# Edge-filter layer, windowed path: message and ReLU intermediates kept in PSUM, with the TensorE and VectorE stage order rearranged

A Trainium2 kernel in raw Bass, reviewed for correctness before it was run.

## The reference

~~~python
import numpy as np
import jax
import jax.numpy as jnp
def _softmax(x, axis=-1):
    return jax.nn.softmax(x, axis=axis)
def _gelu(x):
    return jax.nn.gelu(x, approximate=True)
def _silu(x):
    return jax.nn.silu(x)
def _sigmoid(x):
    return jax.nn.sigmoid(x)
def _layernorm(x, axis=-1, eps=1e-05):
    m = jnp.mean(x, axis=axis, keepdims=True)
    v = jnp.var(x, axis=axis, keepdims=True)
    return (x - m) / jnp.sqrt(v + eps)
def _scatter_add(tgt, idx, src, axis=0):
    return tgt.at[idx].add(src)
def _segment_sum(src, seg, n):
    return jax.ops.segment_sum(src, seg, n)
kernel_name = 'mk_gnn_resnorm_d2_gnn_r8_122367'
def setup_inputs(seed: int=0):
    np.random.seed(seed)
    _w = jnp.asarray
    def _rec_inputs():
        import jax
        import jax.numpy as jnp
        _gk = jax.random.key(seed)
        x = -0.0003713 + 1 * jax.random.normal(jax.random.fold_in(_gk, 1), (12500, 128), jnp.float32)
        _s = jax.random.randint(jax.random.fold_in(_gk, 2), (200000,), 0, 12500, jnp.int32)
        _d = jax.random.randint(jax.random.fold_in(_gk, 3), (200000,), 0, 12500, jnp.int32)
        _loop = jnp.arange(12500, dtype=jnp.int32)
        src = jnp.concatenate([_s, _d, _loop])
        dst = jnp.concatenate([_d, _s, _loop])
        _o = jnp.argsort(dst, stable=True)
        src = src[_o]
        dst = dst[_o]
        edge_attr_32 = jax.random.uniform(jax.random.fold_in(_gk, 11), (412500, 32), jnp.float32, 0.0, 1)
        edge_weight = jax.random.uniform(jax.random.fold_in(_gk, 13), (412500,), jnp.float32, 0.0, 0.999999)
        return (x, src, dst, edge_attr_32, edge_weight)
    x, src, dst, edge_attr_32, edge_weight = _rec_inputs()
    def _L0_gnn_setup():
        import jax, jax.numpy as jnp
        import numpy as np
        LOG2 = float(np.log(2.0))
        def ssp(v):
            return jax.nn.softplus(v) - jnp.asarray(LOG2, v.dtype)
        key = jax.random.key(seed)
        ks = jax.random.split(key, 16)
        N, B, F, R, P = (12500, 128, 64, 32, 200000)
        inp = {'x': jax.random.normal(ks[0], (N, B), jnp.float32), 'f_ij': jax.random.uniform(ks[1], (P, R), jnp.float32), 'rcut_ij': jax.random.uniform(ks[2], (P,), jnp.float32), 'pairlist': jax.random.randint(ks[3], (2, P), 0, N, jnp.int64), 'w_in': jax.random.normal(ks[4], (B, F), jnp.float32) * (1.0 / np.sqrt(B)), 'b_in': jnp.zeros((F,), jnp.float32), 'w_f1': jax.random.normal(ks[5], (R, F), jnp.float32) * (1.0 / np.sqrt(R)), 'b_f1': jnp.zeros((F,), jnp.float32), 'w_f2': jax.random.normal(ks[6], (F, F), jnp.float32) * (1.0 / np.sqrt(F)), 'b_f2': jnp.zeros((F,), jnp.float32), 'w_o1': jax.random.normal(ks[7], (F, B), jnp.float32) * (1.0 / np.sqrt(F)), 'b_o1': jnp.zeros((B,), jnp.float32), 'w_o2': jax.random.normal(ks[8], (B, B), jnp.float32) * (1.0 / np.sqrt(B)), 'b_o2': jnp.zeros((B,), jnp.float32)}
        return inp
    _L0_gnn_all = _L0_gnn_setup()
    _L0_gnn_in = {k: v for k, v in _L0_gnn_all.items() if k in ('w_in', 'b_in', 'w_f1', 'b_f1', 'w_f2', 'b_f2', 'w_o1', 'b_o1', 'w_o2', 'b_o2')}
    del _L0_gnn_all
    def _L1_gnn_setup():
        import jax, jax.numpy as jnp
        import numpy as np
        N_NODES = 12500
        N_EDGES = 400000
        D_IN = 128
        D_OUT = 128
        BN_EPS = 1e-05
        key = jax.random.key(seed)
        k1, k2, k3, k4 = jax.random.split(key, 4)
        x = jax.random.normal(k1, (N_NODES, D_IN), dtype=jnp.float32)
        edge_index = jax.random.randint(k2, (2, N_EDGES), 0, N_NODES, dtype=jnp.int64)
        W = jax.random.normal(k3, (D_IN, D_OUT), dtype=jnp.float32) / np.sqrt(D_IN)
        b = jnp.zeros((D_OUT,), dtype=jnp.float32)
        gamma = jnp.ones((D_OUT,), dtype=jnp.float32)
        beta = jnp.zeros((D_OUT,), dtype=jnp.float32)
        return {'x': x, 'edge_index': edge_index, 'W': W, 'b': b, 'gamma': gamma, 'beta': beta}
    _L1_gnn_all = _L1_gnn_setup()
    _L1_gnn_in = {k: v for k, v in _L1_gnn_all.items() if k in ('W', 'b', 'gamma', 'beta')}
    del _L1_gnn_all
    return {'x': x, 'src': src, 'dst': dst, 'edge_attr_32': edge_attr_32, 'edge_weight': edge_weight, 'L0_gnn_w_in': _L0_gnn_in['w_in'], 'L0_gnn_b_in': _L0_gnn_in['b_in'], 'L0_gnn_w_f1': _L0_gnn_in['w_f1'], 'L0_gnn_b_f1': _L0_gnn_in['b_f1'], 'L0_gnn_w_f2': _L0_gnn_in['w_f2'], 'L0_gnn_b_f2': _L0_gnn_in['b_f2'], 'L0_gnn_w_o1': _L0_gnn_in['w_o1'], 'L0_gnn_b_o1': _L0_gnn_in['b_o1'], 'L0_gnn_w_o2': _L0_gnn_in['w_o2'], 'L0_gnn_b_o2': _L0_gnn_in['b_o2'], 'L1_gnn_W': _L1_gnn_in['W'], 'L1_gnn_b': _L1_gnn_in['b'], 'L1_gnn_gamma': _L1_gnn_in['gamma'], 'L1_gnn_beta': _L1_gnn_in['beta']}
def reference(x, src, dst, edge_attr_32, edge_weight, L0_gnn_w_in, L0_gnn_b_in, L0_gnn_w_f1, L0_gnn_b_f1, L0_gnn_w_f2, L0_gnn_b_f2, L0_gnn_w_o1, L0_gnn_b_o1, L0_gnn_w_o2, L0_gnn_b_o2, L1_gnn_W, L1_gnn_b, L1_gnn_gamma, L1_gnn_beta):
    import jax
    import jax.numpy as jnp
    def _L0_gnn_ref(x, f_ij, rcut_ij, pairlist, w_in, b_in, w_f1, b_f1, w_f2, b_f2, w_o1, b_o1, w_o2, b_o2):
        import jax, jax.numpy as jnp
        import numpy as np
        LOG2 = float(np.log(2.0))
        def ssp(v):
            return jax.nn.softplus(v) - jnp.asarray(LOG2, v.dtype)
        n_atoms = x.shape[0]
        h = x @ w_in + b_in
        Wij = ssp(f_ij @ w_f1 + b_f1) @ w_f2 + b_f2
        Wij = Wij * rcut_ij[:, None]
        idx_i, idx_j = (pairlist[0], pairlist[1])
        x_ij = h[idx_j] * Wij
        agg = jax.ops.segment_sum(x_ij, idx_i, num_segments=n_atoms)
        out = ssp(agg @ w_o1 + b_o1) @ w_o2 + b_o2
        return out
    def _L1_gnn_ref(x, edge_index, W, b, gamma, beta):
        import jax, jax.numpy as jnp
        import numpy as np
        N_NODES = 12500
        N_EDGES = 400000
        D_IN = 128
        D_OUT = 128
        BN_EPS = 1e-05
        N = x.shape[0]
        xw = x @ W
        loop = jnp.arange(N, dtype=edge_index.dtype)
        src = jnp.concatenate([edge_index[0], loop])
        dst = jnp.concatenate([edge_index[1], loop])
        deg = jax.ops.segment_sum(jnp.ones_like(dst, dtype=xw.dtype), dst, num_segments=N)
        dinv = jnp.where(deg > 0, jax.lax.rsqrt(deg), 0.0)
        norm = dinv[src] * dinv[dst]
        msg = xw[src] * norm[:, None]
        out = jax.ops.segment_sum(msg, dst, num_segments=N) + b
        mean = jnp.mean(out, axis=0)
        var = jnp.mean((out - mean) ** 2, axis=0)
        out = (out - mean) * jax.lax.rsqrt(var + BN_EPS) * gamma + beta
        return jax.nn.relu(out)
    edge_index = jnp.stack([src, dst])
    x = _layernorm(x + _L0_gnn_ref(x, edge_attr_32, edge_weight, edge_index, L0_gnn_w_in, L0_gnn_b_in, L0_gnn_w_f1, L0_gnn_b_f1, L0_gnn_w_f2, L0_gnn_b_f2, L0_gnn_w_o1, L0_gnn_b_o1, L0_gnn_w_o2, L0_gnn_b_o2), axis=-1)
    x = _layernorm(x + _L1_gnn_ref(x, edge_index, L1_gnn_W, L1_gnn_b, L1_gnn_gamma, L1_gnn_beta), axis=-1)
    return x
_drawn_inputs = setup_inputs
def setup_inputs(seed=0):
    import zlib
    import numpy as np
    out = dict(_drawn_inputs(seed))
    spreads = {'L0_gnn_b_in': (0.0, 0.1),
     'L0_gnn_b_f1': (0.0, 0.1),
     'L0_gnn_b_f2': (0.0, 0.1),
     'L0_gnn_b_o1': (0.0, 0.1),
     'L0_gnn_b_o2': (0.0, 0.1),
     'L1_gnn_b': (0.0, 0.1),
     'L1_gnn_gamma': (1.0, 0.2),
     'L1_gnn_beta': (0.0, 0.1)}
    factors = {}
    for name, (base, spread) in spreads.items():
        noise = np.random.default_rng([zlib.crc32(name.encode()), seed]).standard_normal(out[name].shape)
        drawn = base * np.exp(spread * noise) if base else spread * noise
        out[name] = jnp.asarray(drawn.astype(out[name].dtype))
    for name, factor in factors.items():
        out[name] = (out[name] * factor).astype(out[name].dtype)
    return out
~~~

## The kernel before

This version passed the check below.

Parts that the change does not touch are left out, as marked.

~~~python
from contextlib import ExitStack
import concourse.bass as bass
from concourse import mybir
F32 = mybir.dt.float32
BF16 = mybir.dt.bfloat16
I32 = mybir.dt.int32
U32 = mybir.dt.uint32
F16 = mybir.dt.float16
ALU = mybir.AluOpType
ACT = mybir.ActivationFunctionType
AX = mybir.AxisListType
P = 128
N, E = 12500, 412500
D, F, R = 128, 64, 32
J = 8
GE = J * P
G = -(-E // GE)
SEEN = G * GE - E
GC = -(-G // P)
GPAD = 416
PAD_NODE = N
TRASH = N + 1
NT = 99 * P
K = 4
NP, NC = 125, 100
B = 4
NB = NC // B
BW = B * NP
LN_EPS = BN_EPS = 1e-5
ZERO_COLS = 1056
ZEROED = 48
BIG = 33084
WORK = 11808
HI = -(-(N + 1) // P)
HALF = HI // 2
CHUNK = 512
TILES = CHUNK // P
SLOTS = 20
GB = 3
CB = GB * GE // CHUNK
NBT = 67
DENSE = NBT * GB
KP = 3
NPG = G - DENSE
KEEN = NPG - KP * NBT
FIRST = ((-10, 9), (-6, 7), (0, 7), (2, 8))
SIDE = SLOTS // 2
SHIFT = 512 - HALF
NBK = HI
BT = 36
BROWS = BT * P
FULL = 3840
HOLE = BROWS - FULL
LAST = FULL // HOLE + 1
PUT = (4 + LAST) // 2
EARLY, LATER = 6, 9
SEG = (13, 8)
SEG_AT = (0, 13 * P)
REST_AT = sum(SEG) * P
REST = BT - sum(SEG)
SEG_FROM = (201, 299)
WIDE = 112
X_USED = 5858
MROW = 3 * F + 2
HA, HB = 13, 8
HG = 32
HN = 13
HPADS = (HG * HN - G) * GE
# ... lines 69 to 104 left out
INPUTS = {"x": "x", "src": "src", "dst": "dst", "edge_attr": "edge_attr_32", "edge_weight": "edge_weight",
# ... lines 106 to 109 left out
class Memory:
    def __init__(self, nc, ctx):
        def sb(name, shape, dt=F32):
            return ctx.enter_context(nc.sbuf_tensor(name, shape, dt))
        self.h_tab = nc.dram_tensor("h_tab", [NT, F], F32)
        self.h_parts = nc.dram_tensor("h_parts", [NT, 3 * F], BF16)
        self.y_tab = nc.dram_tensor("y_tab", [NT, D], F32)
        self.y_parts = nc.dram_tensor("y_parts", [NT, 3 * D], BF16)
        self.x1_tab = nc.dram_tensor("x1_tab", [N, D], F32)
        self.agg_tab = [nc.dram_tensor(f"agg_tab{k}", [NT, F], F32) for k in range(K)]
        self.agg_sum = nc.dram_tensor("agg_sum", [NT, F], F32)
        self.agg_parts = nc.dram_tensor("agg_parts", [NBK * P, 2 * F], F32)
        self.msg_tab = nc.dram_tensor("msg_tab", [NBK * BROWS, MROW], BF16)
        self.out_tab = [nc.dram_tensor(f"out_tab{k}", [NT, D], F32) for k in range(K)]
        self.src_hl = nc.dram_tensor("src_hl", [GC * P, 2, GE], BF16)
        self.dst_hl = nc.dram_tensor("dst_hl", [GC * P, 2, GE], BF16)
        self.deg_tab = nc.dram_tensor("deg_tab", [2, NT], F32)
        self.dinv_tab = nc.dram_tensor("dinv_tab", [N], F32)
# ... lines 128 to 138 left out
        self.ps = ctx.enter_context(nc.psum_tensor("ps", [P, 8, 512], F32))
# ... lines 140 to 192 left out
        self.scattered = [ctx.enter_context(nc.semaphore(f"rows_scattered{s}")) for s in range(2)]
        self.agg_added = [ctx.enter_context(nc.semaphore(f"agg_added{k}")) for k in range(K)]
        self.out_added = [ctx.enter_context(nc.semaphore(f"out_added{k}")) for k in range(K)]
# ... lines 196 to 210 left out
def setup_stages(nc, m, io):
# ... lines 212 to 216 left out
    cols = {"src": m.srcF, "dst": m.dstF}
    rows = {"src": m.src_hl, "dst": m.dst_hl}
    hi_i = work[:, 0:1024].bitcast(I32)
    lo_i = work[:, 1024:2048].bitcast(I32)
# ... lines 221 to 268 left out
    with ExitStack() as ctx:
        def sem(name):
            sems.append(nc.alloc_semaphore(name="setup_" + name))
# ... lines 272 to 293 left out
        NW = 13
        hp_rows = m.h_parts[0:N, :].rearrange("(p c) d -> p (c d)", p=NP)
        @block.sync
        def _(sp):
# ... lines 298 to 310 left out
            for n in range(2 * GC):
                name, c = ("src", "dst")[n // GC], n % GC
                sp.wait_ge(s_hl, n + 1)
                sp.dma_start(rows[name][c * P:(c + 1) * P, :, :], hl[n % 2]).then_inc(s_hlst[n % 2], 16)
            sp.wait_ge(s_x, 32)
            sp.wait_ge(s_hlst[0], 16 * GC)
# ... lines 317 to 705 left out
        alone(g)
def filter_layer(nc, m, io):
    sems = filter_stages(nc, m, io)
    nc.clear_and_free_semaphores(sems)
    nc.all_engine_barrier()
def filter_stages(nc, m, io):
    ps, work = m.ps, m.work
    def slots(at, width, n=2):
        return [work[:, at + width * s:at + width * s + width] for s in range(n)]
    attr = slots(0, J * R)
    weight = slots(512, J)
    hwin = [v.bitcast(BF16) for v in slots(528, 3 * F // 2)]
    drow = [v[0:2, :].bitcast(BF16) for v in slots(720, GE // 2)]
    attrT = work[:, 1744:2000]
    log1p = work[:, 2000:2512]
    relu = work[:, 2512:3024]
    hid = slots(3024, 512)
    pick = [v.bitcast(BF16) for v in slots(4048, J * P // 2)]
    weighed = work[:, 5072:5584]
    hot = work[:, 5584:5584 + NBK * J // 2].bitcast(BF16).rearrange("p (h j) -> p h j", j=J)
    msg = work[:, 7664:8176]
    row = [v.bitcast(BF16).rearrange("p (j c) -> p j c", j=J) for v in slots(8176, J * MROW // 2)]
    far = work[:, 9728:10240].bitcast(BF16)
    tile_hot = m.spare[:, 0:NBK]
    prod = work[:, 10240:10240 + NBK * J].rearrange("p (h j) -> p h j", j=J)
    digit = work[:, 11024:11024 + NBK * J // 2].bitcast(BF16).rearrange("p (h j) -> p h j", j=J)
    lower = work[:, 11416:11544]
    sidx = [v.bitcast(U32) for v in slots(11544, J)]
    rank = slots(11560, J)
    count = slots(11576, 1)
    degrow = m.arena[0:1, :]
    seg = [m.xs_wide[:, SEG[0] * MROW // 2 * t:SEG[0] * MROW // 2 * (t + 1)].bitcast(BF16).rearrange("p (r c) -> p r c", c=MROW)
           for t in range(2)]
    seg_hot = m.xs_wide[:, 2522:2522 + P * SEG[0] // 2].bitcast(BF16)
    seg_low = m.xs_wide[:, 3354:3362].bitcast(BF16)
    seg_small = m.xs_wide[:, 3362:3362 + F]
# ... lines 742 to 770 left out
    first = work[:, 11776:11776 + J]
    dst_i = work[:, 2592:2592 + J].bitcast(I32)
    lo_i = work[:, 2600:2600 + J].bitcast(I32)
    hi_i = work[:, 2608:2608 + J].bitcast(I32)
    lo_f = work[:, 2616:2616 + J]
    hi_f = work[:, 2624:2624 + J]
    NHI = NT // P
    deg_hl = work[0:NHI, 8160:8160 + P]
    tabs = work[0:NP, 0:K * B * F].rearrange("p (k n) -> p k n", k=K)
    half_sum = [work[0:NP, 1024 + 256 * t:1280 + 256 * t] for t in range(3)]
    ps_deg = ps[0:1, 0, 0:P]
    ps_seg = ps[:, 0, P:P + 3 * F]
    ps_hid = ps[:, 1, :]
    ps_filt = ps[:, 2, :]
    ps_row = ps[:, 3, :]
    ps_rank = ps[:, 4, 0:NBK]
    ps_attr = ps[:, 5, 0:2 * P]
    ps_dst = ps[:, 6:8, :].rearrange("p a b -> p (a b)")
    ps_bucket = [ps[:, t, 0:3 * F] for t in range(3)]
    e_ps_attr = ps[:, 1, 0:2 * P]
    e_ps_sum = ps[:, 4, :]
    e_ps_src = ps[:, 5:7, :].rearrange("p a b -> p (a b)")
    e_ps_dst = ps[:, 7, :]
    sems = []
    with ExitStack() as ctx:
        def sem(name):
            sems.append(nc.alloc_semaphore(name="filter_" + name))
            return sems[-1]
        edges_in = [sem("edges_loaded0"), sem("edges_loaded1")]
        window_in = [sem("window_loaded0"), sem("window_loaded1")]
        gathered = [sem("rows_gathered0"), sem("rows_gathered1")]
        scattered = m.scattered
        attr_turned, attr_copied, hid_made, ln_made, hid_done = (
            sem("attr_turned"), sem("attr_copied"), sem("hid_made"), sem("ln_made"), sem("hid_done"))
        act_steps, window_turn = sem("act_steps"), sem("window_turn")
        src_out, dst_out, same_done, far_done, pick_done = (
            sem("src_broadcast"), sem("dst_broadcast"), sem("same_done"), sem("far_done"), sem("pick_done"))
        filt_made, row_picked, weighed_done, msg_done = (
            sem("filter_made"), sem("rows_picked"), sem("weighed_done"), sem("msg_done"))
        high_done, rest_done, mid_done, low_done = sem("high_done"), sem("rest_done"), sem("mid_done"), sem("low_done")
        sum_made, sum_copied, first_done, idx_done = (
            sem("sum_made"), sem("sum_copied"), sem("first_done"), sem("idx_done"))
# ... lines 813 to 835 left out
        def load_weight(sp, g, s, last):
            at = E - GE if last else g * GE
            sp.dma_start(weight[s], io["edge_weight"][bass.ds(at, GE)].rearrange("(p j) -> p j", p=P)).then_inc(window_in[s], 16)
        def sync_windows(sp):
            def load_edges(g, s, last=False):
                load_attr(sp, g, s, last)
                sp.dma_start(drow[s], m.dst_hl[bass.ds(g, 1), :, :].rearrange("o t e -> (o t) e")).then_inc(edges_in[s], 16)
            def load_window(g, s, last=False):
                load_weight(sp, g, s, last)
                base = sp.value_load(m.base_i[0:1, bass.ds(g, 1)], min_val=0, max_val=N)
                sp.dma_start(hwin[s], m.h_parts[bass.ds(base, P), :]).then_inc(window_in[s], 16)
            def turn(k, s):
                before = k - 1
                sp.wait_ge(dst_out, before)
                load_edges(k, s)
                sp.wait_ge(msg_done, before)
                sp.sem_inc(window_turn, 1)
                load_window(before, 1 - s)
# ... lines 854 to 910 left out
            load_edges(G - 1, 0, last=True)
            sp.wait_ge(msg_done, G - 2)
            load_window(G - 2, 1)
            sp.wait_ge(msg_done, G - 1)
            load_window(G - 1, 0, last=True)
            sp.wait_ge(deg_final, 1)
# ... lines 917 to 959 left out
        def sync_general(sp):
# ... lines 961 to 968 left out
            with sp.Fori(0, (G - 3) // 2) as i:
                for s in range(2):
                    k, before = 2 * i + s + 2, 2 * i + s + 1
                    sp.wait_ge(src_out, before)
                    load_edges(k, s)
                    sp.wait_ge(msg_done, before)
                    sp.sem_inc(window_turn, 1)
                    load_window(before, 1 - s)
            sp.wait_ge(src_out, G - 2)
            load_edges(G - 1, 0, last=True)
            sp.wait_ge(msg_done, G - 2)
            load_window(G - 2, 1)
            sp.wait_ge(msg_done, G - 1)
            load_window(G - 1, 0, last=True)
            sp.wait_ge(deg_final, 1)
# ... lines 984 to 1007 left out
        def pe_windows(pe):
            def turn_attr(g, s, turn):
                pe.wait_ge(edges_in[s], 32 * (turn + 1))
                pe.wait_ge(attr_copied, free(g))
                for q in range(2):
                    t = pe.transpose(ps_attr[:, P * q:P * q + P], attr[s][:, P * q:P * q + P], m.ident[:, :])
                t.then_inc(attr_turned, 1)
            def spread_dst(g, s):
                pe.wait_ge(far_done, free(g))
                for q in range(2):
                    mm = pe.matmul(ps_dst[:, 512 * q:512 * q + 512], m.split[:, :], drow[s][:, 512 * q:512 * q + 512],
                                   start=True, stop=True)
                mm.then_inc(dst_out, 1)
            def hidden(g):
                pe.wait_ge(attr_copied, ready(g, 1))
                pe.wait_ge(ln_made, free(g))
                for q in range(4):
                    mm = pe.matmul(ps_hid[:, P * q:P * q + P], m.w1_s[:, q % 2, :], attrT[:, P * (q // 2):P * (q // 2) + P],
                                   start=True, stop=True)
                mm.then_inc(hid_made, 1)
            def rows(g, s, turn):
                pe.wait_ge(window_in[s], 32 * (turn + 1))
                pe.wait_ge(pick_done, ready(g, 0))
                pe.wait_ge(msg_done, free(g))
                for j in range(J):
                    for n in range(3):
                        mm = pe.matmul(ps_row[:, F * j:F * j + F], pick[s][:, P * j:P * j + P], hwin[s][:, F * n:F * n + F],
                                       start=(n == 0), stop=(n == 2))
                mm.then_inc(row_picked, 1)
            def filters(g, s):
                pe.wait_ge(hid_done, ready(g, 1))
                pe.wait_ge(weighed_done, free(g))
                pe.matmul(ps_filt, m.ones3[:, :], m.b2_s[:, :], start=True, stop=False, skip_group_check=True)
                for q in range(J // 2):
                    mm = pe.matmul(ps_filt[:, P * q:P * q + P], hid[s][:, P * q:P * q + P], m.w2_s[:, :],
                                   start=False, stop=(q == J // 2 - 1), skip_group_check=True)
                mm.then_inc(filt_made, 1)
            def prefix(g):
                pe.wait_ge(hots_added, ready(g, 0))
                pe.matmul(ps_rank, lower, tile_hot, start=False, stop=False, skip_group_check=True).then_inc(prefix_made, 1)
            def degrees(g, s):
                pe.wait_ge(deg_added, free(g))
                pe.matmul(ps_deg, count[s], m.ident[:, :], start=True, stop=True).then_inc(deg_turned, 1)
            def totals(g):
                pe.wait_ge(rank_mul, ready(g, 0))
                pe.matmul(ps_rank, m.below[:, :], tile_hot, start=False, stop=False, skip_group_check=True).then_inc(total_made, 1)
            def sum_seg(phase, k, s):
                q = (NBK - 1) * phase + k
                n = SEG[phase]
                pe.wait_ge(seg_hots, q + 2)
                pe.wait_ge(seg_folded, q + 1)
                hots = seg_hot[:, 0:P * n].rearrange("p (n r) -> p n r", r=n)
                for r in range(n):
                    mm = pe.matmul(ps_seg, hots[:, :, r], seg[s][:, r, 0:3 * F], start=(r == 0), stop=(r == n - 1))
                mm.then_inc(seg_summed, 1)
            def stage(before, here, after, part):
                if part and not (isinstance(part[1], int) and part[1] == 0):
                    sum_seg(part[0], part[1] - 1, slot_of(part, here) ^ 1)
                if after:
                    turn_attr(*after)
                    spread_dst(*after[:2])
                    hidden(after[0])
                if here:
                    prefix(here[0])
                    rows(*here)
                    filters(*here[:2])
                    degrees(*here[:2])
                    totals(here[0])
            pe.sem_inc(row_picked, 2)
            pe.sem_inc(filt_made, 2)
            pe.sem_inc(hid_made, 1)
            pe.sem_inc(total_made, 1)
            pe.sem_inc(deg_turned, 2)
            pe.sem_inc(bucket_summed, 3)
            pe.matmul(ps_rank, m.zeros[0:1, 0:P], m.zeros[0:1, 0:NBK], start=True, stop=False, skip_group_check=True)
            pe.wait_ge(tables_put, 4)
            pe.sem_inc(seg_summed, 1)
            staged_parts(pe, G, stage)
            def add_bucket(b, t, i):
                pe.wait_ge(nodes_hot, b + 4)
# ... lines 1088 to 1094 left out
        def pe_general(pe):
            def hidden(g, s, turn):
                pe.wait_ge(edges_in[s], 32 * (turn + 1))
                pe.wait_ge(ln_made, free(g))
                for q in range(2):
                    t = pe.transpose(e_ps_attr[:, P * q:P * q + P], e_attr[s][:, P * q:P * q + P], m.ident[:, :])
                t.then_inc(attr_turned, 1)
                pe.wait_ge(attr_copied, ready(g, 1))
                for q in range(4):
                    mm = pe.matmul(ps_hid[:, P * q:P * q + P], m.w1_s[:, q % 2, :], e_attrT[:, P * (q // 2):P * (q // 2) + P],
                                   start=True, stop=True)
                mm.then_inc(hid_made, 1)
# ... lines 1107 to 1112 left out
            def filters(g, s):
                pe.wait_ge(hid_done, ready(g, 1))
                pe.wait_ge(weighed_done, free(g))
                pe.matmul(ps_filt, m.ones3[:, :], m.b2_s[:, :], start=True, stop=False, skip_group_check=True)
# ... lines 1117 to 1120 left out
            def degrees(g, s, turn):
                pe.wait_ge(window_in[s], 16 * (turn + 1))
                pe.wait_ge(onehots, ready(g, 0))
                for j in range(J):
# ... lines 1125 to 1127 left out
            def add_rows(g, s):
                pe.wait_ge(same_done, ready(g, 1))
                pe.wait_ge(low_done, ready(g, 1))
                pe.wait_ge(sum_copied, free(g))
                for j in range(J):
# ... lines 1133 to 1155 left out
        def _(pe):
# ... lines 1157 to 1161 left out
            pe.wait_ge(attr_turned, G)
        def act_log1p(act, g, log1p, relu, steps):
            if steps == 0:
                act.wait_ge(hid_made, ready(g, 1))
                act.wait_ge(hid_done, free(g))
                nc.scalar.activation(log1p, ps_hid, ACT.Abs, bias=m.b1_s[:, 0:1]).then_inc(act_steps, 1)
            else:
                nc.scalar.activation(relu, ps_hid, ACT.Relu, bias=m.b1_s[:, 0:1])
                act.wait_ge(act_steps, 2 * g + 1)
                nc.scalar.activation(log1p, log1p, ACT.Exp, scale=-1.0).then_inc(act_steps, 1)
                act.wait_ge(act_steps, 2 * g + 2)
                nc.scalar.activation(log1p, log1p, ACT.Ln, scale=0.5, bias=m.half[:, 0:1]).then_inc(ln_made, 1)
        def act_windows(act):
            act.sem_inc(attr_copied, 1)
            act.sem_inc(ln_made, 1)
            act.sem_inc(far_done, 1)
            act.sem_inc(sums_out, 3)
            def pick_rows(g, s):
# ... lines 1180 to 1184 left out
                act.wait_ge(far_done, ready(g, 1))
                nc.scalar.activation(pick[s], far, ACT.Relu, bias=1.0, scale=-1.0, accum_out=count[s]).then_inc(pick_done, 1)
            def stage(before, here, after):
                if after:
# ... lines 1189 to 1192 left out
                if before:
                    g, s, turn = before
                    act.wait_ge(msg_done, ready(g, 1))
                    act.wait_ge(scattered[s], 128 * turn + 16 * PUT)
                    nc.scalar.copy(row[s][:, :, 0:F], msg.rearrange("p (j f) -> p j f", j=J)).then_inc(high_done, 1)
                if after:
                    act_log1p(act, after[0], log1p, relu, 0)
                if before:
                    g, s, _ = before
                    act.wait_ge(rest_done, ready(g, 0))
                    nc.scalar.copy(row[s][:, :, F:2 * F], msg.rearrange("p (j f) -> p j f", j=J)).then_inc(mid_done, 1)
                if after:
                    act_log1p(act, after[0], log1p, relu, 1)
                    pick_rows(*after[:2])
            staged(act, G, stage)
# ... lines 1208 to 1217 left out
        def act_general(act):
            act.sem_inc(attr_copied, 1)
            act.sem_inc(ln_made, 1)
            act.sem_inc(sum_copied, 1)
            def stage(before, here, after):
# ... lines 1223 to 1227 left out
                if before:
                    g, s, _ = before
                    act.wait_ge(msg_done, ready(g, 1))
                    act.wait_ge(sum_made, free(g))
                    nc.scalar.copy(parts[s][:, 0:J * F], e_msg).then_inc(high_done, 1)
# ... lines 1233 to 1250 left out
        def _(act):
# ... lines 1252 to 1257 left out
            act.wait_ge(attr_copied, G)
        def dve_hidden(dve, g, hid, relu, log1p):
            dve.wait_ge(ln_made, ready(g, 1))
            dve.wait_ge(filt_made, free(g))
            nc.vector.tensor_tensor(hid, relu, log1p, ALU.add).then_inc(hid_done, 1)
        def dve_weigh(dve, g, s, weighed):
            dve.wait_ge(filt_made, ready(g, 2))
            nc.vector.tensor_tensor(weighed.rearrange("p (j f) -> p j f", j=J), ps_filt.rearrange("p (j f) -> p j f", j=J),
                                    weight[s].unsqueeze(2).to_broadcast([P, J, F]), ALU.mult).then_inc(weighed_done, 1)
            dve.wait_ge(weighed_done, ready(g, 1))
        def dve_windows(dve):
            nc.vector.tensor_copy(digit, m.iota_w[:, 0:NBK].unsqueeze(2).to_broadcast([P, NBK, J])).then_inc(tables_put, 1)
            nc.vector.tensor_scalar(lower, m.below[:, :], -1.0, 1.0, ALU.mult, ALU.add).then_inc(tables_put, 1)
            for s in range(2):
                nc.vector.memset(row[s][:, :, MROW - 1:MROW], 0.0).then_inc(tables_put, 1)
            dve.sem_inc(nodes_hot, 3)
            dve.sem_inc(deg_added, 1)
            dve.wait_ge(tables_put, 4)
            dve.wait_ge(deg_zeroed, 16)
            def message(g, s):
                dve_weigh(dve, g, s, weighed)
                dve.wait_ge(row_picked, ready(g, 2))
                dve.wait_ge(low_done, free(g))
                nc.vector.tensor_tensor(msg, ps_row, weighed, ALU.mult).then_inc(msg_done, 1)
            def rank_hots(g):
                nc.vector.tensor_tensor(hot, digit, m.hi16[:, bass.ds(g * J, J)].unsqueeze(1).to_broadcast([P, NBK, J]),
                                        ALU.is_equal).then_inc(hot_done, 1)
                dve.wait_ge(hot_done, ready(g, 0))
                dve.wait_ge(total_made, free(g))
                nc.vector.tensor_reduce(tile_hot, hot, AX.X, ALU.add).then_inc(hots_added, 1)
            def ranks(g, s):
                dve.wait_ge(prefix_made, ready(g, 0))
                nc.vector.tensor_tensor(prod, hot, ps_rank.unsqueeze(2).to_broadcast([P, NBK, J]), ALU.mult).then_inc(rank_mul, 1)
                dve.wait_ge(rank_mul, ready(g, 0))
                nc.vector.tensor_reduce(rank[s], prod.rearrange("p h j -> p j h"), AX.X, ALU.add).then_inc(rank_done, 1)
            def rest(g, s):
                dve.wait_ge(high_done, ready(g, 0))
                nc.vector.tensor_tensor(msg.rearrange("p (j f) -> p j f", j=J), msg.rearrange("p (j f) -> p j f", j=J),
                                        row[s][:, :, 0:F], ALU.subtract).then_inc(rest_done, 1)
            def low(g, s):
                nc.vector.scalar_tensor_tensor(row[s][:, :, 3 * F], m.hi16[:, bass.ds(g * J, J)], -float(P),
                                               m.srcF[:, bass.ds(g * J, J)], ALU.mult, ALU.add)
                dve.wait_ge(mid_done, ready(g, 0))
                nc.vector.tensor_tensor(row[s][:, :, 2 * F:3 * F], msg.rearrange("p (j f) -> p j f", j=J), row[s][:, :, F:2 * F],
                                        ALU.subtract).then_inc(low_done, 1)
            def places(g, s):
                dve.wait_ge(rank_done, ready(g, 0))
                nc.vector.tensor_tensor(sidx[s], rank[s], m.stat[:, bass.ds(g * J, J)], ALU.add).then_inc(idx_done, 1)
            def degrees(g):
# ... lines 1307 to 1322 left out
                q = (NBK - 1) * phase + k
                n = SEG[phase]
                dve.wait_ge(seg_in[s], seg_loads(phase, s, k))
                dve.wait_ge(seg_hots, q + 1)
                nc.vector.tensor_copy(seg_low[:, 0:n], seg[s][:, 0:n, 3 * F]).then_inc(seg_lows, 1)
                dve.wait_ge(seg_lows, q + 1)
                dve.wait_ge(seg_summed, q + 1)
                nc.vector.tensor_tensor(seg_hot[:, 0:P * n].rearrange("p (n r) -> p n r", r=n), node_early[:, :, 0:n],
                                        seg_low[:, 0:n].unsqueeze(1).to_broadcast([P, P, n]), ALU.is_equal).then_inc(seg_hots, 1)
            def seg_loads(phase, s, k):
                return 16 * (((NBK - s) // 2) * phase + 1) + 8 * (k - s)
            def part_stores(phase, s, k):
                return 16 * (((NBK - s) // 2) * phase + 1) + 8 * (k - s)
            def stage(before, here, after, part):
                if before:
                    message(*before[:2])
                if here:
                    rank_hots(here[0])
                if part and not (isinstance(part[1], int) and part[1] == 0):
                    fold_seg(part[0], part[1] - 1, slot_of(part, here) ^ 1)
                if before:
                    degrees(before[0])
                    rest(*before[:2])
                if here:
                    ranks(*here[:2])
                if before:
                    low(*before[:2])
                    places(*before[:2])
                if after:
                    dve_hidden(dve, after[0], hid[after[1]], relu, log1p)
                if part and not (isinstance(part[1], int) and part[1] == NBK - 1):
                    hot_seg(part[0], part[1], slot_of(part, here))
            for t in range(2):
                dve.sem_inc(parts_out[t], 16)
            dve.sem_inc(seg_folded, 1)
            dve.sem_inc(seg_hots, 1)
            nc.vector.tensor_copy(node_early, m.iota_w[:, :].unsqueeze(2).to_broadcast([P, P, BT])).then_inc(tables_put, 1)
            dve.wait_ge(tables_put, 5)
            staged_parts(dve, G, stage)
            dve.sem_inc(deg_final, 1)
            dve.wait_ge(total_made, free(G))
            dve.wait_ge(bucket_in[0], 16)
            nc.vector.tensor_copy(node_of, node_early).then_inc(tables_put, 1)
            dve.wait_ge(tables_put, 6)
# ... lines 1367 to 1376 left out
        def dve_general(dve):
# ... lines 1378 to 1395 left out
            def indices(g, s):
                if not isinstance(g, int):
                    dve.wait_ge(msg_done, g)
                nc.vector.tensor_copy(gidx[s], m.dstF[:, bass.ds(g * J, J)]).then_inc(gidx_done, 1)
            def matches(g, s, turn, tiles):
# ... lines 1401 to 1409 left out
            def places(g, s):
# ... lines 1411 to 1416 left out
                nc.vector.tensor_scalar(e_sidx[s], first, m.trash[:, 0:1], None, ALU.add).then_inc(idx_done, 1)
            def message(g, s, turn):
                dve_weigh(dve, g, s, e_weighed)
                dve.wait_ge(gathered[s], 128 * turn + 128)
                dve.wait_ge(low_done, free(g))
                nc.vector.tensor_tensor(e_msg, grow[s], e_weighed, ALU.mult).then_inc(msg_done, 1)
            def rest(g, s):
                dve.wait_ge(high_done, ready(g, 0))
                nc.vector.tensor_tensor(e_msg, e_msg, parts[s][:, 0:J * F], ALU.subtract).then_inc(rest_done, 1)
            def low(g, s):
                dve.wait_ge(mid_done, ready(g, 0))
                nc.vector.tensor_tensor(parts[s][:, 2 * J * F:], e_msg, parts[s][:, J * F:2 * J * F], ALU.subtract).then_inc(low_done, 1)
            def stage(before, here, after):
                if before:
                    message(*before)
                if here:
                    matches(*here, range(0, J // 2))
# ... lines 1434 to 1445 left out
            dve.wait_ge(deg_counted, ready(G - 1, 1))
            dve.wait_ge(msg_done, ready(G - 1, 1))
            nc.vector.tensor_copy(deg_hl, e_ps_dst[0:NHI, 0:P]).then_inc(deg_final, 1)
        @block.vector
        def _(dve):
            dve.sem_inc(hid_done, 1)
            dve.sem_inc(weighed_done, 1)
            dve.sem_inc(msg_done, 1)
            dve.sem_inc(low_done, 1)
            flag = dve.value_load(m.flag_i[0:1, 0:1], min_val=0, max_val=1)
            with dve.If(flag == 1):
# ... lines 1457 to 1460 left out
        def pool_windows(pool):
# ... lines 1462 to 1464 left out
            def scatter(g, s, turn):
                pool.wait_ge(idx_done, ready(g, 0))
                pool.wait_ge(low_done, ready(g, 1))
                pool.sem_inc(pool_turn, 1)
                for j in range(J):
# ... lines 1470 to 1501 left out
        def pool_general(pool):
            for k in range(K):
                zero_table(pool, m.agg_tab[k], F, m.zeros, m.agg_added[k])
            def gather(g, s, turn):
                pool.wait_ge(gidx_done, ready(g, 0))
                if not isinstance(g, int):
                    pool.wait_ge(msg_done, g)
                pool.sem_inc(pool_turn, 1)
                for j in range(J):
# ... lines 1511 to 1595 left out
def node_update(nc, m, io):
# ... lines 1597 to 1599 left out
    log1p = work[:, 3072:3072 + BW]
    relu = work[:, 3584:3584 + BW]
    hid = [work[:, 4096 + 512 * s:4096 + 512 * s + BW] for s in range(2)]
    xn = [work[0:NP, 5120 + 512 * s:5632 + 512 * s] for s in range(2)]
# ... lines 1604 to 1610 left out
    y_rest = work[0:NP, 10040:10552]
    rows = m.arena[:, 0:N].rearrange("f (p c) -> f c p", c=NC)
    with ExitStack() as ctx:
        def sem(name):
            return ctx.enter_context(nc.semaphore(name))
# ... lines 1616 to 1621 left out
        agg_turned, agg_copied = sem("agg_turned"), sem("agg_copied")
        hid_made, act_steps, ln_made, hid_done = sem("hidden_made"), sem("act_order"), sem("hidden_ln"), sem("hidden_done")
        out_made, res_done = sem("out_made"), sem("residual_done")
        x_biased = sem("x_biased")
# ... lines 1626 to 1688 left out
        def _(pe):
# ... lines 1690 to 1693 left out
            def output(g, s):
                pe.wait_ge(hid_done, ready(g, 1))
                pe.wait_ge(res_done, free(g))
                for t in range(B):
# ... lines 1698 to 1721 left out
            def hidden(g):
                pe.wait_ge(agg_copied, ready(g, 1))
                pe.wait_ge(ln_made, free(g))
                pe.matmul(ps_h, m.wo1_s[:, :], aggT, start=True, stop=True).then_inc(hid_made, 1)
            def turn_y(g, s):
# ... lines 1727 to 1746 left out
        def _(act):
# ... lines 1748 to 1750 left out
            act.sem_inc(agg_copied, 1)
            act.sem_inc(ln_made, 1)
            act.sem_inc(xT_copied, 1)
            act.sem_inc(y_scaled, 1)
# ... lines 1755 to 1769 left out
            def abs_relu(g):
                act.wait_ge(hid_made, ready(g, 0))
                act.wait_ge(hid_done, free(g))
                nc.scalar.activation(log1p, ps_h, ACT.Abs, bias=m.bo1_s[:, 0:1]).then_inc(act_steps, 1)
                nc.scalar.activation(relu, ps_h, ACT.Relu, bias=m.bo1_s[:, 0:1])
            def exp_ln(g):
                act.wait_ge(act_steps, 2 * g + 1)
                nc.scalar.activation(log1p, log1p, ACT.Exp, scale=-1.0).then_inc(act_steps, 1)
                act.wait_ge(act_steps, 2 * g + 2)
                nc.scalar.activation(log1p, log1p, ACT.Ln, scale=0.5, bias=m.half[:, 0:1]).then_inc(ln_made, 1)
            def scale_y(g, s, turn):
                act.wait_ge(y_made, ready(g, 0))
# ... lines 1782 to 1817 left out
        def _(dve):
            dve.sem_inc(x1_stored[0], 16)
            dve.sem_inc(x1_stored[1], 16)
            dve.sem_inc(norm.normed, 2)
            dve.sem_inc(hid_done, 1)
            dve.sem_inc(res_done, 1)
            dve.sem_inc(yT_copied, 1)
# ... lines 1825 to 1829 left out
            def stage(at):
# ... lines 1831 to 1844 left out
                if at[1]:
                    g, s, _ = at[1]
                    dve.wait_ge(ln_made, ready(g, 1))
                    dve.wait_ge(out_made, free(g))
                    nc.vector.tensor_tensor(hid[s], relu, log1p, ALU.add).then_inc(hid_done, 1)
                if at[-1]:
                    g = at[-1][0]
                    dve.wait_ge(y_turned, ready(g, 2))
                    nc.vector.tensor_copy(rows[:, bass.ds(g * B, B), :],
                                          ps_yT.rearrange("f (t p) -> f t p", t=B)).then_inc(yT_copied, 1)
            staged_wide(dve, NB, stage)
def graph_layer(nc, m, io):
# ... lines 1857 to 1877 left out
    ps_tot = ps[:, 6, 0:BW]
    rows = m.arena[:, 0:N].rearrange("f (p c) -> f c p", c=NC)
    with ExitStack() as ctx:
        def sem(name):
            return ctx.enter_context(nc.semaphore(name))
# ... lines 1883 to 1942 left out
        def dense_products(pe):
# ... lines 1944 to 1946 left out
            def window(n, s, turn):
                pe.wait_ge(gathered[s], 128 * turn + 128)
                pe.wait_ge(pick_done, ready(n, 0))
                pe.wait_ge(win_added, free(n))
                for j in range(J):
# ... lines 1952 to 2007 left out
        def dense_copies(act):
# ... lines 2009 to 2014 left out
            def unit(b, pair, c, h, first, last):
                u = 2 * b + h
                if not (last and h):
                    for i in range(CB):
                        copy(CB * (u + 1) + i, u + 1, 1 - h, i)
            def rows(b):
                act.wait_ge(applied, 2 * b + 4)
                act.wait_ge(comb_made, free(b))
                nc.scalar.copy(m.rows, ps_rows).then_inc(rows_out, 1)
            act.wait_ge(cols_put, 9)
            for i in range(CB):
                copy(i, 0, 0, i)
            batches(act, unit, rows)
        def dense_hots(dve):
            def indices(n, t):
                nc.vector.tensor_copy(m.gidx[t], m.srcF[:, bass.ds(J * (DENSE + n), J)]).then_inc(gidx_done, 1)
            def picks(n, s):
                dve.wait_ge(win_made, free(n))
                for j in range(J):
                    last = nc.vector.tensor_scalar(m.pick[s][:, P * j:P * j + P], m.iota_half[:, 0:P],
                                                   m.dstF[:, bass.ds(J * (DENSE + n) + j, 1)], None, ALU.is_equal)
                last.then_inc(pick_done, 1)
            def add_window(n, s, combs):
                base = dve.value_load(m.base_i[0:1, bass.ds(DENSE + n, 1)], min_val=0, max_val=N)
# ... lines 2039 to 2308 left out
def norm_and_store(nc, m, io):
# ... lines 2310 to 2320 left out
    with ExitStack() as ctx:
        def sem(name):
            return ctx.enter_context(nc.semaphore(name))
# ... lines 2324 to 2436 left out
def kernel(**inputs):
# ... lines 2438 to 2442 left out
    for name, given in INPUTS.items():
        a = np.ascontiguousarray(inputs[given])
        arrays[f"in_{name}"] = a
        io[name] = nc.dram_tensor(f"in_{name}", a.shape, mybir.dt.from_np(a.dtype), kind="ExternalInput").ap()
    io["out"] = nc.dram_tensor("out", (N, D), F32, kind="ExternalOutput").ap()
# ... lines 2448 to 2451 left out
~~~

## The change

The windowed path stops keeping `msg` and `relu` in SBUF. It reuses the PSUM banks the matmuls already fill: `msg` is formed in place in `ps_row` and `relu` in place in `ps_hid`. TensorE picks a group's rows one stage later, just before VectorE needs them, and the next group's attribute transposes move to the front of the stage. VectorE splits the rank step into `shares` and `ranks`: `shares`, which TensorE's `totals` waits for, stays ahead of the low-part work, and `ranks` now runs after it.

~~~diff
--- before.py
+++ after.py
@@ -717,14 +717,12 @@
     hwin = [v.bitcast(BF16) for v in slots(528, 3 * F // 2)]
     drow = [v[0:2, :].bitcast(BF16) for v in slots(720, GE // 2)]
     attrT = work[:, 1744:2000]
     log1p = work[:, 2000:2512]
-    relu = work[:, 2512:3024]
     hid = slots(3024, 512)
     pick = [v.bitcast(BF16) for v in slots(4048, J * P // 2)]
     weighed = work[:, 5072:5584]
     hot = work[:, 5584:5584 + NBK * J // 2].bitcast(BF16).rearrange("p (h j) -> p h j", j=J)
-    msg = work[:, 7664:8176]
     row = [v.bitcast(BF16).rearrange("p (j c) -> p j c", j=J) for v in slots(8176, J * MROW // 2)]
     far = work[:, 9728:10240].bitcast(BF16)
     tile_hot = m.spare[:, 0:NBK]
     prod = work[:, 10240:10240 + NBK * J].rearrange("p (h j) -> p h j", j=J)
@@ -782,8 +780,9 @@
     ps_seg = ps[:, 0, P:P + 3 * F]
     ps_hid = ps[:, 1, :]
     ps_filt = ps[:, 2, :]
     ps_row = ps[:, 3, :]
+    msg, relu = ps_row, ps_hid
     ps_rank = ps[:, 4, 0:NBK]
     ps_attr = ps[:, 5, 0:2 * P]
     ps_dst = ps[:, 6:8, :].rearrange("p a b -> p (a b)")
     ps_bucket = [ps[:, t, 0:3 * F] for t in range(3)]
@@ -1019,17 +1018,17 @@
                                    start=True, stop=True)
                 mm.then_inc(dst_out, 1)
             def hidden(g):
                 pe.wait_ge(attr_copied, ready(g, 1))
-                pe.wait_ge(ln_made, free(g))
+                pe.wait_ge(hid_done, free(g))
                 for q in range(4):
                     mm = pe.matmul(ps_hid[:, P * q:P * q + P], m.w1_s[:, q % 2, :], attrT[:, P * (q // 2):P * (q // 2) + P],
                                    start=True, stop=True)
                 mm.then_inc(hid_made, 1)
             def rows(g, s, turn):
                 pe.wait_ge(window_in[s], 32 * (turn + 1))
                 pe.wait_ge(pick_done, ready(g, 0))
-                pe.wait_ge(msg_done, free(g))
+                pe.wait_ge(low_done, free(g))
                 for j in range(J):
                     for n in range(3):
                         mm = pe.matmul(ps_row[:, F * j:F * j + F], pick[s][:, P * j:P * j + P], hwin[s][:, F * n:F * n + F],
                                        start=(n == 0), stop=(n == 2))
@@ -1045,8 +1044,9 @@
             def prefix(g):
                 pe.wait_ge(hots_added, ready(g, 0))
                 pe.matmul(ps_rank, lower, tile_hot, start=False, stop=False, skip_group_check=True).then_inc(prefix_made, 1)
             def degrees(g, s):
+                pe.wait_ge(pick_done, ready(g, 0))
                 pe.wait_ge(deg_added, free(g))
                 pe.matmul(ps_deg, count[s], m.ident[:, :], start=True, stop=True).then_inc(deg_turned, 1)
             def totals(g):
                 pe.wait_ge(rank_mul, ready(g, 0))
@@ -1060,17 +1060,19 @@
                 for r in range(n):
                     mm = pe.matmul(ps_seg, hots[:, :, r], seg[s][:, r, 0:3 * F], start=(r == 0), stop=(r == n - 1))
                 mm.then_inc(seg_summed, 1)
             def stage(before, here, after, part):
+                if after:
+                    turn_attr(*after)
+                    spread_dst(*after[:2])
+                if before:
+                    rows(*before)
                 if part and not (isinstance(part[1], int) and part[1] == 0):
                     sum_seg(part[0], part[1] - 1, slot_of(part, here) ^ 1)
                 if after:
-                    turn_attr(*after)
-                    spread_dst(*after[:2])
                     hidden(after[0])
                 if here:
                     prefix(here[0])
-                    rows(*here)
                     filters(*here[:2])
                     degrees(*here[:2])
                     totals(here[0])
             pe.sem_inc(row_picked, 2)
@@ -1273,22 +1275,23 @@
             dve.sem_inc(nodes_hot, 3)
             dve.sem_inc(deg_added, 1)
             dve.wait_ge(tables_put, 4)
             dve.wait_ge(deg_zeroed, 16)
-            def message(g, s):
+            def message(g, s, turn):
+                dve.wait_ge(window_in[s], 32 * (turn + 1))
                 dve_weigh(dve, g, s, weighed)
                 dve.wait_ge(row_picked, ready(g, 2))
-                dve.wait_ge(low_done, free(g))
                 nc.vector.tensor_tensor(msg, ps_row, weighed, ALU.mult).then_inc(msg_done, 1)
             def rank_hots(g):
                 nc.vector.tensor_tensor(hot, digit, m.hi16[:, bass.ds(g * J, J)].unsqueeze(1).to_broadcast([P, NBK, J]),
                                         ALU.is_equal).then_inc(hot_done, 1)
                 dve.wait_ge(hot_done, ready(g, 0))
                 dve.wait_ge(total_made, free(g))
                 nc.vector.tensor_reduce(tile_hot, hot, AX.X, ALU.add).then_inc(hots_added, 1)
-            def ranks(g, s):
+            def shares(g):
                 dve.wait_ge(prefix_made, ready(g, 0))
                 nc.vector.tensor_tensor(prod, hot, ps_rank.unsqueeze(2).to_broadcast([P, NBK, J]), ALU.mult).then_inc(rank_mul, 1)
+            def ranks(g, s):
                 dve.wait_ge(rank_mul, ready(g, 0))
                 nc.vector.tensor_reduce(rank[s], prod.rearrange("p h j -> p j h"), AX.X, ALU.add).then_inc(rank_done, 1)
             def rest(g, s):
                 dve.wait_ge(high_done, ready(g, 0))
@@ -1334,21 +1337,23 @@
             def part_stores(phase, s, k):
                 return 16 * (((NBK - s) // 2) * phase + 1) + 8 * (k - s)
             def stage(before, here, after, part):
                 if before:
-                    message(*before[:2])
+                    message(*before)
                 if here:
                     rank_hots(here[0])
                 if part and not (isinstance(part[1], int) and part[1] == 0):
                     fold_seg(part[0], part[1] - 1, slot_of(part, here) ^ 1)
                 if before:
                     degrees(before[0])
                     rest(*before[:2])
                 if here:
-                    ranks(*here[:2])
+                    shares(here[0])
                 if before:
                     low(*before[:2])
                     places(*before[:2])
+                if here:
+                    ranks(*here[:2])
                 if after:
                     dve_hidden(dve, after[0], hid[after[1]], relu, log1p)
                 if part and not (isinstance(part[1], int) and part[1] == NBK - 1):
                     hot_seg(part[0], part[1], slot_of(part, here))
~~~

## The check

The check is the build for the chip, then a run in the instruction-level simulator with its race detector on. The run must end, and the outputs must be finite and agree with the reference within bounds. The ways it can end:

A. it passes
B. a data race: two accesses to the same memory (SBUF, PSUM or DRAM) that nothing orders, a PSUM bank conflict among them
C. a semaphore race: a wait that different increments can meet, or an increment or clear that is not ordered with a wait and can change what the wait sees
D. deadlock or hang: instructions wait on each other for ever, whether the build finds the cycle, the simulator stops, or the run times out
E. NaN or inf turns up in an output or on the way
F. wrong values: finite, but they differ from the reference by more than the check allows
G. a read of memory that was never written or still holds another tile's data, or an access out of bounds
H. the build refuses the kernel: no space, an operand or instruction that the hardware rules do not allow, or a check of the builder such as low-precision accumulation
I. the chip stops the program with an error

## The review, before the run

`ready` and `free` are not shown. Their initial increments imply `ready(g, n) = g+1+n` and `free(g) = g+1`. Stage g has before = g-1, here = g, after = g+1.

**Bank 3 (`ps_row`, now also `msg`).**
- The chain is PE `rows`, DVE `message`, ACT high copy, DVE `rest`, ACT mid copy, DVE `low`. The links are `row_picked`, `msg_done`, `high_done`, `rest_done`, `mid_done`.
- It closes with `pe.wait_ge(low_done, free(g))`. `low_done` starts at 1, so g+1 means `low(g-1)` has finished.
- The dropped DVE wait on `low_done` is covered through PE, because `row_picked` for g follows `low(g-1)`.
- No two engines share the bank unordered.

**Bank 1 (`ps_hid`, now also `relu`).**
- PE writes it, ACT `Abs` reads it, ACT `Relu` rewrites it in place, and DVE reads it after `ln_made`.
- The next write waits on `pe.wait_ge(hid_done, free(g))`, which is `hid` of g-1. The old `ln_made` wait would have been too early; the new one is right.
- `Relu` carries no increment, but the later `Ln` on the same engine does. The old version relied on that too.
- `ps_bucket[1]` reuses the bank only after `nodes_hot`, which follows DVE's last read.

**Operand rules.** The Trainium skill's "PSUM — Partial Sum Buffer" allows a VectorE instruction one PSUM tensor input. `message`, `rest`, `low` and `dve_hidden` each pair one PSUM input with an SBUF one. All writes into PSUM are fp32, and the bf16 outputs go to SBUF.

**Waits that PE program order used to imply.**
- `filters(g)` now precedes `rows(g)`, so `filt_made` no longer proves that `weight[s]` landed. `dve.wait_ge(window_in[s], 32 * (turn + 1))` replaces it: two DMAs of 16 per turn.
- `load_window(g+2)` follows `msg_done` for g, so no later increment can meet that wait early, and `hwin` and `weight` are not overwritten early.
- `degrees(g)` reads `count[s]` before `rows(g)` runs; `pe.wait_ge(pick_done, ready(g, 0))` was added.
- `pick[s]` for g+2 is written after ACT's high copy of g. That copy waits on `msg_done`, so `rows(g)` has finished.

**Bank 0.** `sum_seg` still precedes `degrees(g)` on PE, and `fold_seg` precedes `degrees(g-1)` on DVE. `deg_added` and `seg_folded` still separate the engines.

**Bank 4 and ranks.**
- `shares(g)` reads `ps_rank` after `prefix_made`, and `totals(g)` waits on `rank_mul`.
- `hot` is rewritten only after `ranks(g)` has waited on `rank_mul`.
- `places(g-1)` uses the other `rank` slot. `prod` is rewritten after the next `hot_done` wait, as before.

**Deadlock.**
- PE stage g waits on `edges_in` for g+1, issued after `spread_dst(g-1)` and `message(g-3)`. `rows(g-1)` needs `low(g-2)` from DVE stage g-1.
- `hidden(g+1)` needs `hid` of g from stage g-1. `prefix(g)` needs `rank_hots(g)`, which follows `message(g-1)`, whose rows are already issued.
- `filters(g)` needs `weighed` of g-1, and `totals(g)` needs `shares(g)`, after `rest(g-1)`. No cycle appears.
- One hidden dependency remains: `turn_attr` now precedes `sum_seg`. If SP's omitted segment code waited on this stage's sum before loading edges g+1, PE and SP would lock. That would have stalled the old version every stage, so it is unlikely.

**Ends and arguments.** PE and DVE share `staged_parts`, so the last stage with before = G-1 reaches PE. `before` is a triple, as ACT unpacks it. `message(*before)` and `rows(*before)` take three arguments.

**General path.** Helpers take `log1p` and `relu` as parameters, and `dst_i` sat inside the old `relu` columns. That path therefore appears to have its own buffers. Sorted `dst` should also take the window path.

**Numerics.** The same fp32 operations run in the same order, with no new rounding.

**Least trusted place.** `Abs` reads `ps_hid`, and `Relu` overwrites it on ACT without waiting on `act_steps`. This is a write after a read on one in-order engine; the measured same-engine hazard in "VectorE: DVE Perf Modes" is a read after a write. Only a detector that demands a semaphore here as well would object.

Chances: A 76%, B 11%, C 2%, D 5%, E 1%, F 2%, G 1%, H 2%, I 0%.
Forecast: A

## The result

The version passed the check. It also gave the right result on a Trainium2 chip.

## An earlier try

An earlier version of this change failed with a data race:

~~~text
RaceCondition: Single-core race (core 0)
READ(big) without proper synchronization with prior op WRITE(big) that updates filter_window_loaded0 to 16, but this READ only waited on filter_window_loaded0 >= 0 since its last clear or decrement (64 increments before that are not counted). The prior op is SDMA packets on HWDGE queue of SP (qSPDynamicHW) engines 0,1,2,3,4,5,6,7,8,9,10,11,12,13,14,15 (#20 on engine 0).
Prior Instruction I-1259 :  SP DMACopy out=[dt.float32@big_set+16640:[[33084, 128], [1, 8]]] in=[dt.float32@in_edge_weight_set:[[8, 128], [1, 8]]] queue=qSPDynamicHW mode=Copy oob_is_err=True cce_op=AluOpType.bypass single_packet=False ant_dge_precooked=True  update:S[filter_window_loaded0]+=16
Current Instruction I-4202 : DVE TensorTensor wait:S[filter_filter_made]>=R[DVE_tmp_4199] out=[dt.float32@big_set+21200:[[33084, 128], [1, 512]]] in=[dt.float32@ps_set+1024:[[4096, 128], [1, 512]], dt.float32@big_set+16640:[[33084, 128], [1, 8], [0, 64]]] op=AluOpType.mult  update:S[filter_weighed_done]++1
~~~

From that version to this one:

~~~diff
--- before.py
+++ after.py
@@ -1039,18 +1039,19 @@
                 pe.matmul(ps_filt, m.ones3[:, :], m.b2_s[:, :], start=True, stop=False, skip_group_check=True)
                 for q in range(J // 2):
                     mm = pe.matmul(ps_filt[:, P * q:P * q + P], hid[s][:, P * q:P * q + P], m.w2_s[:, :],
                                    start=False, stop=(q == J // 2 - 1), skip_group_check=True)
                 mm.then_inc(filt_made, 1)
             def prefix(g):
                 pe.wait_ge(hots_added, ready(g, 0))
                 pe.matmul(ps_rank, lower, tile_hot, start=False, stop=False, skip_group_check=True).then_inc(prefix_made, 1)
             def degrees(g, s):
+                pe.wait_ge(pick_done, ready(g, 0))
                 pe.wait_ge(deg_added, free(g))
                 pe.matmul(ps_deg, count[s], m.ident[:, :], start=True, stop=True).then_inc(deg_turned, 1)
             def totals(g):
                 pe.wait_ge(rank_mul, ready(g, 0))
                 pe.matmul(ps_rank, m.below[:, :], tile_hot, start=False, stop=False, skip_group_check=True).then_inc(total_made, 1)
             def sum_seg(phase, k, s):
                 q = (NBK - 1) * phase + k
                 n = SEG[phase]
                 pe.wait_ge(seg_hots, q + 2)
@@ -1269,19 +1270,20 @@
         def dve_windows(dve):
             nc.vector.tensor_copy(digit, m.iota_w[:, 0:NBK].unsqueeze(2).to_broadcast([P, NBK, J])).then_inc(tables_put, 1)
             nc.vector.tensor_scalar(lower, m.below[:, :], -1.0, 1.0, ALU.mult, ALU.add).then_inc(tables_put, 1)
             for s in range(2):
                 nc.vector.memset(row[s][:, :, MROW - 1:MROW], 0.0).then_inc(tables_put, 1)
             dve.sem_inc(nodes_hot, 3)
             dve.sem_inc(deg_added, 1)
             dve.wait_ge(tables_put, 4)
             dve.wait_ge(deg_zeroed, 16)
-            def message(g, s):
+            def message(g, s, turn):
+                dve.wait_ge(window_in[s], 32 * (turn + 1))
                 dve_weigh(dve, g, s, weighed)
                 dve.wait_ge(row_picked, ready(g, 2))
                 nc.vector.tensor_tensor(msg, ps_row, weighed, ALU.mult).then_inc(msg_done, 1)
             def rank_hots(g):
                 nc.vector.tensor_tensor(hot, digit, m.hi16[:, bass.ds(g * J, J)].unsqueeze(1).to_broadcast([P, NBK, J]),
                                         ALU.is_equal).then_inc(hot_done, 1)
                 dve.wait_ge(hot_done, ready(g, 0))
                 dve.wait_ge(total_made, free(g))
                 nc.vector.tensor_reduce(tile_hot, hot, AX.X, ALU.add).then_inc(hots_added, 1)
@@ -1330,19 +1332,19 @@
                 dve.wait_ge(seg_summed, q + 1)
                 nc.vector.tensor_tensor(seg_hot[:, 0:P * n].rearrange("p (n r) -> p n r", r=n), node_early[:, :, 0:n],
                                         seg_low[:, 0:n].unsqueeze(1).to_broadcast([P, P, n]), ALU.is_equal).then_inc(seg_hots, 1)
             def seg_loads(phase, s, k):
                 return 16 * (((NBK - s) // 2) * phase + 1) + 8 * (k - s)
             def part_stores(phase, s, k):
                 return 16 * (((NBK - s) // 2) * phase + 1) + 8 * (k - s)
             def stage(before, here, after, part):
                 if before:
-                    message(*before[:2])
+                    message(*before)
                 if here:
                     rank_hots(here[0])
                 if part and not (isinstance(part[1], int) and part[1] == 0):
                     fold_seg(part[0], part[1] - 1, slot_of(part, here) ^ 1)
                 if before:
                     degrees(before[0])
                     rest(*before[:2])
                 if here:
                     shares(here[0])
~~~

## Which parts matter

Each of these was run through the same check:

- the change without its part at lines 1031 to 1064 (from `pe.wait_ge(msg_done, free(g))`) of the kernel before: deadlocked ("DeadlockException: Deadlock detected! / simulate(): machine quiescent with 5 timeline(s) still parked — deadlock: /   core 0 I-12649: parked on SemWait { wait: SyncWait { sync_type: semaphore, id: 124, ant_name: Some("filter_dst_broadcast"), wait_mode: sem_ge_reg, wait_value: None, wait_reg: Some("SP_tmp_1283") }, receive_overhead_ns: 0 }")

## Why

The change moves `rows` behind `filters` and keeps `msg` and `relu` in PSUM, so orderings that TensorE program order used to give had to be stated again and the bank-refill waits had to move.

**`weight[s]`, decided by the earlier try.** In the kernel before, PE ran `rows(*here)` before `filters(*here[:2])`. `rows` waits on `window_in`, so `filt_made` also proved that the weights had landed. Now `rows` of a group runs one stage after its `filters`, and `filt_made` proves nothing about the load.
- The earlier try had no wait on DVE and failed there. The weight DMA wrote `big_set+16640`, and the multiply into `big_set+21200` had waited on `filter_window_loaded0 >= 0`.
- With `work` at 16128, those are `weight[0]` (512) and `weighed` (5072), and the PSUM input at +1024 is `ps_filt`. The DMA's source has no offset, so it is group 0's load.
- The passing version has `dve.wait_ge(window_in[s], 32 * (turn + 1))`. Each turn adds 16 for `weight` and 16 for `hwin`.
- The next load of that slot comes after `sp.wait_ge(msg_done, before)`. With `msg_done` starting at 1, that is the group's own `message`, so no later increment can meet this wait early.

**`count[s]`.** `degrees(g)` leaned on the same order through `pick_done` inside `rows`. The new `pe.wait_ge(pick_done, ready(g, 0))` replaces it. The earlier try lacked this line too, but its error names only the weights, so no run shows what this omission alone does.

**Bank 3.** `msg` is now `ps_row`, so the bank is in use until `low`. `pe.wait_ge(low_done, free(g))`, with `low_done` starting at 1, holds `rows(g)` until `low(g-1)`. Keeping `msg_done` there would let PE overwrite the message while DVE's `low` may still be reading it (not run alone). The wait dropped from `message` is covered, because `row_picked` of g follows `low(g-1)`.

**Bank 1.** `relu` is now `ps_hid`, and DVE reads it after `ln_made`. `pe.wait_ge(hid_done, free(g))` waits for that read. The old `ln_made` wait fires before it (not run alone). `Abs` reads the bank and `Relu` then writes it on the same in-order engine. The race detector accepted this.

**Order inside a stage.** DVE runs `message(*before)` and then `rank_hots(here[0])`. PE runs `rows(*before)` and then `prefix(here[0])`. Had `prefix` come first, PE would wait for `hots_added`, which lies behind `message`, and `message` would wait for `row_picked`, which lies behind `prefix` (not run).

**The run with a part left out.** Lines 1031 to 1064 hold the `low_done` wait, the `pick_done` wait and the inserted block at the head of PE's `stage`. The deletions of the old `turn_attr`, `spread_dst` and `rows` calls lie below that range and stayed.
- PE's `stage` therefore calls none of the three. In `turn`, SP stands at `sp.wait_ge(dst_out, before)`, ahead of `load_edges`. The increment, `mm.then_inc(dst_out, 1)`, is in `spread_dst`, which no stage reaches.
- That fits a parked wait on `filter_dst_broadcast`. The run shows that the calls must exist somewhere. It says nothing about either new wait.

**Not settled.** The `low_done`, `hid_done` and `pick_done` waits were never removed singly, so their need is read from the code. `staged_parts`, `ready`, `free` and much of SP's segment code are left out. The run with a part left out parked in the windowed path's `turn`; no run shown is known to have executed the general path.

## On a chip

The result states that a Trainium2 chip also gave the right output, so what a simulator pass leaves open was tried once. The Trainium skill's "PSUM — Partial Sum Buffer" says that two engines in one bank and quadrant at once raise an error and mostly give wrong data. One correct run does not prove every timing safe, and the orderings above rest on the code.

## The review in hindsight

The forecast was right. The deciding step was asking which waits PE program order used to imply: "`filters(g)` now precedes `rows(g)`, so `filt_made` no longer proves that `weight[s]` landed." That is exactly the race the earlier try hit. The review also checked the added wait's count and that no later load could meet it early. It treated `count[s]` the same way.

The place it trusted least was `Relu` overwriting what `Abs` reads in `ps_hid`. The run closed that: the detector did not object.

One step was weaker than the rest. On `turn_attr` now preceding `sum_seg`, it argued that a segment dependency "would have stalled the old version every stage". In the old order `sum_seg` came first, so such a dependency would only have serialised the stage there, while locking the new one. That was an argument from plausibility, resting on SP lines that are left out. The pass closes it; the review had no line that did.

## What to carry to other kernels

When an instruction group moves to a later stage, list every buffer that its waits protected for other readers too, check what orders each such reader now, and add a wait where nothing does. Here `filt_made` had silently covered a DMA load, and moving `rows` after `filters` turned that into a race. When an intermediate moves into the PSUM bank that the matmul fills, check that the refill waits for every access to that bank, the last reader's included; one reader's semaphore covers the other accesses only where they are ordered before it. A part-left-out run that also loses calls tests the calls, so check what it still executes before reading it as evidence about a wait.
